# A change to a kernel

A Trainium2 kernel in raw Bass. Each change is traced through the code before it is run; then its result is given, and at the end why.

## The inputs

From the reference program:

~~~python
kernel_name = 'mk_early_fusion_d1_tok_img1024_r4_8d2848'
~~~

The reference program's inputs, by name, type and shape:

~~~text
x: float32 [16, 3, 96, 96]
txt: float32 [16, 128, 256]
L0_tok_W: float32 [768, 256]
L0_tok_b: float32 [256]
L0_tok_cls_token: float32 [1, 1, 256]
L0_attn_W_qkv: float32 [768, 256]
L0_attn_W_o: float32 [256, 256]
L0_ffn_router_w: float32 [256, 8]
L0_ffn_w1: float32 [8, 256, 1024]
L0_ffn_b1: float32 [8, 1024]
L0_ffn_w2: float32 [8, 1024, 256]
L0_ffn_b2: float32 [8, 256]
L0_ffn_gamma: float32 [8, 256]
L0_ffn_beta: float32 [8, 256]
~~~

## The kernel

This version passes the check below. Parts that the changes do not touch are left out, as marked.

~~~python
from contextlib import ExitStack
import numpy as np
import concourse.bass as bass
from concourse import mybir
F32 = mybir.dt.float32
F16 = mybir.dt.float16
BF16 = mybir.dt.bfloat16
I32 = mybir.dt.int32
U32 = mybir.dt.uint32
ALU = mybir.AluOpType
ACT = mybir.ActivationFunctionType
AX = mybir.AxisListType
P = 128
# ... lines 14 to 16 left out
KP = CH * PATCH * PATCH // P
D = 256
KD = D // P
TXT = 128
S = 1 + NPATCH + TXT
SR = S + 1
TAIL = S - P
HEAD = 1 + NPATCH
NH, DK = 16, 16
PAIRS = NH // 2
# ... lines 27 to 35 stand in the diff
LN1_EPS = 1e-5
MOE_EPS = 1e-6
MSCALE = 16.0
TAIL_UNITS = [(0, 3, 3), (6, 1, 1)]
ST_UNITS = [(0, 3), (3, 3), (6, 2)]
SLOT = 64
def wait_apart(eng, sem, value, stood):
    if not isinstance(value, int):
        value = eng.to_reg(value)
    eng.wait_ge(stood, 1)
    eng.wait_ge(sem, value)
class Chain:
    def __init__(self, eng, sem, base, stood=None):
        self.eng, self.sem, self.base, self.stood, self.n = eng, sem, base, stood, 0
    def __call__(self, ins, alone=False):
        self.n += 1
        ins.then_inc(self.sem, 1)
        if alone:
            wait_apart(self.eng, self.sem, self.base + self.n, self.stood)
        else:
            self.eng.wait_ge(self.sem, self.base + self.n)
def stage_attention(nc, a, wts):
    W1H, W1L, W2H, W2L = wts
    with ExitStack() as ctx:
        sb = lambda n, s, d: ctx.enter_context(nc.sbuf_tensor(n, s, d))
        ps = lambda n, s, d=F32: ctx.enter_context(nc.psum_tensor(n, s, d))
        sem = lambda n: ctx.enter_context(nc.semaphore(n))
        ident = sb("ident", [P, P], F32)
        ident_h = sb("ident_h", [P, P], F16)
# ... lines 65 to 72 left out
        wq_h = sb("wq_h", [P, KD, 3 * D], F16)
# ... lines 74 to 77 left out
        mhalf = sb("mhalf", [P, 2, 1], F32)
# ... lines 79 to 84 left out
        xh = sb("xh", [P, KD, 2 * P], F16)
        xl = sb("xl", [P, KD, 2 * P], F16)
# ... lines 87 to 92 left out
        QA = sb("QA", [P, 2, PAIRS, SR], F16)
# ... lines 94 to 100 left out
        PH = sb("PH", [P, 2, PAIRS, S], F16)
        PL = PT[:, :, :, :].rearrange("p a j t -> p (a j t)").bitcast(F16)\
# ... lines 103 to 159 left out
        def await_(eng, name, value):
            if isinstance(value, int) and value <= 0:
                return
            eng.wait_ge(s[name], value)
# ... lines 164 to 176 left out
        def _(sp):
# ... lines 178 to 184 left out
            def load_rows(dst, b, landed):
                sp.dma_start(dst[0:1, 0, :], a["cls"].rearrange("a b d -> (a b) d")).then_inc(landed, 16)
                sp.dma_start(dst[1:HEAD, 0, :], a["pe_rows"][bass.ds(b * NPATCH, NPATCH), :]).then_inc(landed, 16)
                sp.dma_start(dst[HEAD:P, 0, :], txt[bass.ds(b * TXT, P - HEAD), :]).then_inc(landed, 16)
                sp.dma_start(dst[0:TAIL, 1, :], txt[bass.ds(b * TXT + P - HEAD, TAIL), :]).then_inc(landed, 16)
            def load_w1(b):
                sp.dma_start(stg[:, :].rearrange("p (a f) -> p a f", a=1),
                             a["w1"].rearrange("e (k p) f -> p (e k) f", p=P)[:, bass.ds(b, 1), :]).then_inc(s["wst"], 16)
            def load_w2(b):
                sp.dma_start(stg[:, :].rearrange("p (a f) -> p a f", a=4),
                             a["w2"].rearrange("e (k p) f -> p (e k) f", p=P)[:, bass.ds(b * 4, 4), :]).then_inc(s["wst"], 16)
            def move_maxima(b, par):
                sp.wait_ge(s["mt_ok"], 2 * b + 2)
                rows = QA[48:113:64, par]
                sp.dma_start(rows[:, :, 0:P], mT_m[:, :]).then_inc(s["mrow"], 16)
# ... lines 200 to 203 left out
            def store_h2(b):
                sp.wait_ge(s["h2_ok"], b + 1)
                sp.dma_start(a["h2_rows"][bass.ds(b * S, P), :], HR[:, 0, :]).then_inc(s["h2_out"], 16)
                sp.dma_start(a["h2_rows"][bass.ds(b * S + P, TAIL), :], HR[0:TAIL, 1, :]).then_inc(s["h2_out"], 16)
# ... lines 208 to 214 left out
            def one(b, par):
                if there(b + 1):
                    await_(sp, "xn_ok", b + 1)
                    load_rows(H, b + 1, s["h_in"])
                if there(b) and there(b - 1):
                    await_(sp, "wlo", 2 * b)
# ... lines 221 to 223 left out
                if there(b - 2):
# ... lines 225 to 227 left out
                    await_(sp, "x2_ok", normed)
                    await_(sp, "h2_out", stored)
                    load_rows(HR, b - 2, s["hr_in"])
                if there(b):
                    await_(sp, "wlo", 2 * b + 1)
# ... lines 233 to 238 left out
        def _(pool):
# ... lines 240 to 254 left out
            def rsqrt(ve, rs, done, wanted, b):
                pool.wait_ge(s[wanted], b + 1)
                nc.gpsimd.tensor_tensor(rs[:, :, :], ve[:, :, :], mhalf[:, :, :], ALU.pow).then_inc(s[done], 1)
            def rope(b):
                pool.wait_ge(s["rt_ok"], 3 * b + 3)
                await_(pool, "hi_ok", 4 * b)
                nc.gpsimd.tensor_tensor(rt1[:, :, :], rt1[:, :, :], rt2[:, :, :], ALU.add).then_inc(s["rope_ok"], 1)
            def lows(b):
                pool.wait_ge(s["hi_ok"], 4 * b + 4)
                r = rt1[:, :, :].rearrange("p a (q h d) -> p a q h d", q=2, h=NH)
                for q, slot in ((0, 2), (1, 1)):
                    nc.gpsimd.tensor_tensor(blk[:, :, q, :, slot * DK:(slot + 1) * DK], r[:, :, q],
                                            blk[:, :, q, :, 0:DK], ALU.subtract).then_inc(s["lo_ok"], 1)
# ... lines 268 to 279 left out
            def weights_low(b):
                pool.wait_ge(s["ph_ok"], 3 * b + 2)
                nc.gpsimd.tensor_tensor(PL[:, 1], PT[:, 1], PH[:, 1], ALU.subtract).then_inc(s["pl_odd_ok"], 1)
                pool.wait_ge(s["ph_ok"], 3 * b + 3)
                nc.gpsimd.tensor_tensor(PLt[0:TAIL], PTt[0:TAIL], PHt[0:TAIL], ALU.subtract).then_inc(s["pl_odd_ok"], 1)
            def gates(b):
                pool.wait_ge(s["ed_ok"], b + 1)
                await_(pool, "scattered", 64 * b)
                nc.gpsimd.tensor_tensor(e1[:, :, :], ed[:, :, :], consts[:, 0:1].rearrange("p (o a) -> p o a", o=1).to_broadcast([P, 2, 1]),
                                        ALU.add).then_inc(s["gate_step"], 1)
                pool.wait_ge(s["gate_step"], 4 * b + 1)
                nc.gpsimd.tensor_tensor(XR[:, :, 0, D:D + 1], e1[:, :, :],
                                        consts[:, 1:2].rearrange("p (o a) -> p o a", o=1).to_broadcast([P, 2, 1]),
                                        ALU.pow).then_inc(s["gate_step"], 1)
                pool.wait_ge(s["gate_step"], 4 * b + 2)
                nc.gpsimd.tensor_tensor(XR[:, :, 1, D:D + 1], XR[:, :, 0, D:D + 1], ed[:, :, :], ALU.mult).then_inc(s["gate_step"], 1)
                step = consts[:, 2:3].rearrange("p (o a) -> p o a", o=1).to_broadcast([P, 2, 2])
                nc.gpsimd.tensor_tensor(dest[:, :, :], dest[:, :, :], step, ALU.add).then_inc(s["gate_step"], 1)
                pool.wait_ge(s["gate_step"], 4 * b + 4)
                nc.gpsimd.tensor_tensor(XR[:, :, :, D + 1:D + 2].rearrange("p a c o -> p a (c o)"), dest[:, :, :],
                                        consts[:, 3:4].rearrange("p (o a) -> p o a", o=1).to_broadcast([P, 2, 2]), ALU.add).then_inc(s["row_ok"], 1)
            def scatter(b):
# ... lines 302 to 304 left out
                for half, n in ((0, P), (1, TAIL)):
                    for c in range(2):
                        nc.gpsimd.indirect_dma_start(
                            out=a["slots"], out_offset=bass.IndirectOffsetOnAxis(ap=slotu[0:n, half, c:c + 1], axis=0),
                            in_=XR[0:n, half, c, :], in_offset=None).then_inc(s["scattered"], 16)
# ... lines 310 to 330 left out
        def _(act):
            act.dma_start(pw, a["tok_w"].rearrange("(k p) d -> p k d", p=P)).then_inc(s["tokw_in"], 16)
            act.dma_start(pb, a["tok_b"].rearrange("(a d) -> a d", a=1).to_broadcast([P, D])).then_inc(s["tokb_in"], 16)
# ... lines 334 to 336 left out
            nc.scalar.activation(wq_h[:, :, :], wq32, ACT.Copy, scale=WSCALE).then_inc(s["wcv"], 1)
            nc.scalar.activation(wo_h[:, :, :], wo32, ACT.Copy, scale=WSCALE).then_inc(s["wcv"], 1)
            act.wait_ge(s["cleared"], 1)
            act.wait_ge(s["wcv"], 4)
            def x_high(b):
                act.wait_ge(s["xT_ps"], b + 1)
                nc.scalar.activation(xh[:, :, :], A6[:, :].rearrange("p (k t) -> p k t", k=KD), ACT.Copy).then_inc(s["xh_ok"], 1)
            def v_copy(b, par):
                act.wait_ge(s["v_ps"], b + 1)
                await_(act, "pv_ps", b - 1)
                nc.scalar.activation(VH[:, par, :, :, 0:DK], A6[:, :].rearrange("p (a h d) -> p a h d", a=2, h=NH),
                                     ACT.Copy, scale=VSCALE / WSCALE).then_inc(s["v_ok"], 1)
            def highs(b):
                act.wait_ge(s["rope_ok"], b + 1)
                await_(act, "qa_ps", 4 * b)
                r = rt1[:, :, :].rearrange("p a (q h d) -> p a q h d", q=2, h=NH)
                for q, slot in ((0, 0), (1, 0), (0, 1), (1, 2)):
                    nc.scalar.activation(blk[:, :, q, :, slot * DK:(slot + 1) * DK], r[:, :, q], ACT.Copy).then_inc(s["hi_ok"], 1)
# ... lines 355 to 430 left out
        def _(dve):
# ... lines 432 to 468 left out
            def rotate(b):
# ... lines 470 to 473 left out
                def table(v, which):
# ... lines 475 to 482 left out
            def maxima(b):
# ... lines 484 to 490 left out
                for c0, (a0, n, gap) in zip((0, 6), TAIL_UNITS):
                    for odd in range(2):
                        u += 1
                        dve.wait_ge(s["s_ps"], 8 * b + u)
                        nc.vector.tensor_reduce(mx_t[:, c0 + odd * n:c0 + odd * n + n],
                                                AS[odd][:, 0:n * S].rearrange("p (j t) -> p j t", j=n), AX.X, ALU.max).then_inc(s["s_max"], 1)
            def weights_low(b):
                dve.wait_ge(s["ph_ok"], 3 * b + 1)
                nc.vector.tensor_tensor(PL[:, 0], PT[:, 0], PH[:, 0], ALU.subtract).then_inc(s["pl_ok"], 1)
            def v_low(b, par):
                dve.wait_ge(s["v_ok"], b + 1)
                nc.vector.scalar_tensor_tensor(out=VL[:, par, :, :, 0:DK], in0=A6[:, :].rearrange("p (a h d) -> p a h d", a=2, h=NH),
                                               scalar=VSCALE / WSCALE, in1=VH[:, par, :, :, 0:DK],
                                               op0=ALU.mult, op1=ALU.subtract).then_inc(s["vl_ok"], 1)
            def maxima_turned(b):
                dve.wait_ge(s["mt_ps"], b + 1)
                nc.vector.tensor_scalar(mT_m[:, :], AS[0][0:2 * PAIRS, 0:P], -1.0 / MSCALE, None, ALU.mult).then_inc(s["mt_ok"], 1)
                nc.vector.tensor_scalar(mT_t[:, :], AS[0][0:8, P:2 * P], -1.0 / MSCALE, None, ALU.mult).then_inc(s["mt_ok"], 1)
            def w_low(b, which):
                dve.wait_ge(s["whi"], 2 * b + which + 1)
                n, high, low = ((1, W1H, W1L), (4, W2H, W2L))[which]
                nc.vector.scalar_tensor_tensor(out=low[:, bass.ds(b * n, n), :], in0=stg[:, :].rearrange("p (a f) -> p a f", a=n),
                                               scalar=WSCALE, in1=high[:, bass.ds(b * n, n), :],
                                               op0=ALU.mult, op1=ALU.subtract).then_inc(s["wlo"], 1)
            RS = 11
            def o_norm(b):
                dve.wait_ge(s["pv_ps"], b + 1)
                await_(dve, "ot_ps", b)
# ... lines 519 to 522 left out
                for half, n in ((0, P), (1, TAIL)):
                    nc.vector.tensor_tensor(On[0:n, half, :].rearrange("p (h d) -> p h d", h=NH), sums[half][0:n, :, 0:DK],
                                            rec[0:n, half, :].rearrange("p (h a) -> p h a", a=1).to_broadcast([n, NH, DK]),
                                            ALU.mult).then_inc(s["on_ok"], 1)
            def o_low(b):
                dve.wait_ge(s["oh_ok"], b + 1)
                nc.vector.tensor_tensor(ol, A7[:, :].rearrange("p (k t) -> p k t", k=KD), oh,
                                        ALU.subtract).then_inc(s["ol_ok"], 1)
            def residual(b, link):
                dve.wait_ge(s["pj_ps"], b + 1)
                dve.wait_ge(s["hr_in"], 64 * b + 64)
                nc.vector.scalar_tensor_tensor(out=HR[:, :, :], in0=A7[:, :].rearrange("p (a t) -> p a t", a=2),
                                               scalar=1.0 / WSCALE, in1=HR[:, :, :], op0=ALU.mult, op1=ALU.add).then_inc(s["h2_ok"], 1)
                dve.wait_ge(s["h2_ok"], b + 1)
                stats(link, HR, st2, mv2, ve2).then_inc(s["ve2_ok"], 1)
            def norm2_apply(b):
                await_(dve, "scattered", 64 * b)
                dve.wait_ge(s["rs2_ok"], b + 1)
                normed(HR, mv2, rs2, XR[:, :, 0, 0:D]).then_inc(s["x2_ok"], 1)
            def choose(b, link):
# ... lines 543 to 549 left out
                nc.vector.tensor_tensor(df[:, :, :], m8[:, :, 1:2], m8[:, :, 0:1], ALU.subtract).then_inc(s["df_ok"], 1)
# ... lines 551 to 608 left out
            nc.vector.tensor_copy(a["total"][:, :], run[:, 0, :])
        @block.tensor
        def _(pe):
            mm = nc.tensor.matmul
# ... lines 613 to 632 left out
            def x_turn(b):
                pe.wait_ge(s["xn_ok"], b + 1)
                await_(pe, "vl_ok", b)
                turn(A6, xn, "xT_ps")
            def project_qk(b, half):
                if half == 0:
                    pe.wait_ge(s["xl_ok"], b + 1)
                    await_(pe, "qa_ev", 4 * b)
# ... lines 641 to 665 left out
            def wait_bank(b, u):
                await_(pe, "s_max", 8 * b + (u - 2))
            def scores(b, par):
                pe.wait_ge(s["qa_ev"], 4 * b + 4)
                await_(pe, "mt_ok", 2 * b)
                u = 0
                for r in range(2):
                    for odd in range(2):
# ... lines 674 to 678 left out
                        rows = slice(64 * odd, 64 * odd + 64)
# ... lines 680 to 683 left out
                for a0, n, gap in TAIL_UNITS:
                    for odd in range(2):
# ... lines 686 to 690 left out
                        rows = slice(64 * odd, 64 * odd + 64)
# ... lines 692 to 697 left out
            def maxima_turn(b):
                pe.wait_ge(s["s_max"], 8 * b + 8)
                nc.tensor.transpose(AS[0][0:2 * PAIRS, 0:P], mx_m[:, :, :].rearrange("p a j -> p (a j)"), ident[:, :])
                nc.tensor.transpose(AS[0][0:8, P:2 * P], mx_t[:, :], ident[:, :]).then_inc(s["mt_ps"], 1)
            def scores_turned(b, par, units):
                for u in units:
                    odd = u % 2
                    rows = slice(64 * odd, 64 * odd + 64)
                    if u >= 2:
                        wait_apart(pe, s["exp_ok"], 8 * b + u - 1, s["cleared"])
                    elif u == 0:
                        await_(pe, "on_ok", 4 * b)
# ... lines 710 to 720 left out
            def values(b, par):
                w = DK + 1
                pe.wait_ge(s["vl_ok"], b + 1)
                for odd in range(2):
                    pe.wait_ge(*((s["pl_ok"], b + 1), (s["pl_odd_ok"], 2 * b + 1))[odd])
                    for h in range(odd, NH, 2):
                        wh, wl = PH[:, odd, h // 2, 0:P], PL[:, odd, h // 2, 0:P]
# ... lines 728 to 743 left out
            def o_turn(b):
                pe.wait_ge(s["on_ok"], 4 * b + 4)
                await_(pe, "slot_ok", b)
# ... lines 747 to 772 left out
            def one(b, par):
# ... lines 774 to 799 left out
                if there(b - 1):
                    scores(b - 1, 1 - par)
                if there(b - 3):
                    logits(b - 3)
                if there(b - 1):
                    maxima_turn(b - 1)
                if there(b - 2):
                    values(b - 2, par)
                    values_tail(b - 2, par)
                if there(b - 3):
# ... lines 810 to 815 stand in the diff
        sb = lambda n, s, d: ctx.enter_context(nc.sbuf_tensor(n, s, d))
        sem = lambda n: ctx.enter_context(nc.semaphore(n))
        ident = sb("ident2", [P, P], F32)
        ones = sb("ones2", [P, P], F32)
        gam = sb("gam", [P, E, D], F32)
        bet = sb("bet", [P, E, D], F32)
        b2s = sb("b2s", [P, E, D], F32)
        b1s = sb("b1s", [P, E * KF], F32)
        pad = sb("pad", [P, XROW], F32)
        tc_ = sb("tc_", [1, TILES * E + E], F32)
        ctot = sb("ctot", [P, E], F32)
        ni = sb("ni", [1, 2, E], I32)
        ntf = sb("ntf", [1, E], F32)
        cum = sb("cum", [1, E], F32)
        gap = sb("gap", [1, E], F32)
        ge = sb("ge", [1, TILES, E], F32)
        gp = sb("gp", [1, TILES, E], F32)
# ... lines 833 to 862 stand in the diff
        block = ctx.enter_context(nc.Block())
        def rounds(eng, one):
            for t in range(RING):
                one(t, t)
            with eng.Fori(1, TILES // RING) as g:
                for c in range(RING):
                    one(g * RING + c, c)
            for t in range(TILES // RING * RING, TILES + 3):
                one(t, t % RING)
        def there(t):
            return not isinstance(t, int) or 0 <= t < TILES
        def await_(eng, sem_, value):
            if isinstance(value, int) and value <= 0:
                return
            eng.wait_ge(sem_, value)
        def expert_of(eng, t):
# ... lines 879 to 894 stand in the diff
            def load(t, c):
                row = sp.value_load(table[0:1, bass.ds(t + TILES, 1)], min_val=0, max_val=E * REG)
                free = t - (RING - 1)
                if not isinstance(t, int):
                    free = sp.to_reg(free)
# ... lines 900 to 906 stand in the diff
            rounds(sp, one)
        @block.tensor
# ... lines 909 to 934 stand in the diff
                    ins.then_inc(s["h_ps"], 1)
# ... lines 936 to 949 stand in the diff
            def one(t, c):
                before = (c - 1) % RING
                if there(t - 1) and (before not in expert or c == 0):
                    expert[before] = expert_of(pe, t - 1)
                if there(t):
                    expert[c] = expert_of(pe, t)
                if there(t) and there(t + 1):
                    turn(t + 1, (c + 1) % RING)
                if there(t):
                    up(t, c, expert[c])
                if there(t - 1):
                    down(t - 1, before, expert[before])
            rounds(pe, one)
        @block.scalar
        def _(act):
            act.wait_ge(s["c_in"], 16 * 4)
            for dst, n in ((b2s, "b2"), (gam, "gamma"), (bet, "beta")):
                act.dma_start(dst[:, :, :].rearrange("p e d -> p (e d)"),
                              a[n].rearrange("(o e) d -> o (e d)", o=1).to_broadcast([P, E * D])).then_inc(s["params_in"], 16)
            act.wait_ge(s["tab"], 1)
# ... lines 970 to 999 stand in the diff
            link = Chain(dve, s["setup_step"], 0)
# ... lines 1001 to 1015 stand in the diff
            link(nc.vector.tensor_tensor(gp[:, :, :], ge[:, :, :],
# ... lines 1017 to 1023 stand in the diff
                ins = nc.vector.tensor_tensor(tf[:, j, :], tf[:, j, :], tf[:, 2, :], ALU.mult)
            link(ins)
            link(nc.vector.tensor_scalar(tf[:, 2, :], tf[:, 2, :], -float(E * REG), float(E * REG), ALU.mult, ALU.add))
            link(nc.vector.tensor_tensor(tf[:, 1, :], tf[:, 1, :], tf[:, 2, :], ALU.add))
            link(nc.vector.tensor_tensor(zf[:, :], ctot[0:1, :], tc_[:, TILES * E:], ALU.add))
            nc.vector.tensor_copy(table[:, 0:2 * TILES], tf[:, 0:2, :].rearrange("o a t -> o (a t)"))
            nc.vector.tensor_copy(table[:, 2 * TILES:], zf[:, :]).then_inc(s["tab"], 1)
# ... lines 1031 to 1067 stand in the diff
                link = Chain(dve, s["norm_step2"], (t - 2) * CH, s["tab"])
                c2 = (c - 2) % RING
                if there(t) and there(t + 1):
                    x_low(t + 1, (c + 1) % RING)
# ... lines 1072 to 1111 stand in the diff
                if there(t - 2):
                    rsqrt(t - 2)
                if there(t - 3):
                    scatter(t - 3, (c - 3) % RING)
# ... lines 1116 to 1123 stand in the diff
    NCH = 11
    RC = ROWS // NCH
    with ExitStack() as ctx:
        sb = lambda n, s, d: ctx.enter_context(nc.sbuf_tensor(n, s, d))
        sem = lambda n: ctx.enter_context(nc.semaphore(n))
        h = sb("hc", [PR, ROWS, D], F32)
        y = sb("yc", [PR, ROWS, 2, D], F32)
        s_in = [sem(f"c_in{i}") for i in range(NCH)]
        sum_ok = sem("sum_ok")
        half_ok = sem("half_ok")
        out_done = sem("out_done")
        block = ctx.enter_context(nc.Block())
        hv = a["h2_rows"].rearrange("(p r) d -> p r d", p=PR)
        yv = a["y_rows"].rearrange("(p r c) d -> p r c d", p=PR, c=2)
        ov = a["out"].rearrange("b s d -> (b s) d").rearrange("(p r) d -> p r d", p=PR)
        @block.sync
        def _(sp):
            for i in range(NCH):
                r = slice(i * RC, (i + 1) * RC)
# ... lines 1143 to 1145 left out
        def _(dve):
            for i in range(NCH):
                r = slice(i * RC, (i + 1) * RC)
                dve.wait_ge(s_in[i], 32)
                nc.vector.tensor_tensor(h[:, r, :], h[:, r, :], y[:, r, 0, :], ALU.add).then_inc(half_ok, 1)
                dve.wait_ge(half_ok, i + 1)
                nc.vector.tensor_tensor(h[:, r, :], h[:, r, :], y[:, r, 1, :], ALU.add).then_inc(sum_ok, 1)
        @block.scalar
        def _(act):
            for i in range(NCH):
                r = slice(i * RC, (i + 1) * RC)
# ... lines 1157 to 1159 left out
def build(nc, a):
    with ExitStack() as ctx:
        a["total"] = ctx.enter_context(nc.sbuf_tensor("total", [P, E], F32))
# ... lines 1163 to 1165 left out
                   sb("W2H", [P, E * KF, D]), sb("W2L", [P, E * KF, D]))
# ... lines 1167 to 1169 left out
def constants():
# ... lines 1171 to 1188 left out
    st = np.zeros_like(ct)
    for half, n in ((0, P), (1, TAIL)):
# ... lines 1191 to 1196 left out
    c["upper"] = bf16_bits(np.triu(np.ones((P, P), np.float32), 1))
    c["ones_b"] = bf16_bits(np.ones((P, 2)))
    r = np.zeros((P, 24), np.float32)
    r[:, 0:E] = np.arange(E)
    r[:, 8:16] = np.arange(E) * REG
    r[TAIL:, 17] = 100.0
    for half in range(2):
# ... lines 1204 to 1206 left out
    pad = np.zeros((P, XROW), np.float32)
    pad[:, D + 1] = 1.0e6
    c["pad"] = pad
    t = np.zeros((1, TILES * E + E), np.float32)
    t[0, :TILES * E] = np.repeat(np.arange(TILES), E)
    t[0, TILES * E:] = np.arange(E) * REG
    c["tile_c"] = t
    return c
def kernel(**inputs):
    import numpy as _np
    import concourse.bacc as _bacc
    from concourse import mybir as _mybir
# ... lines 1219 to 1221 left out
    arrays = {
        "patch_t": x.transpose(1, 3, 5, 0, 2, 4).reshape(CH * PATCH * PATCH, NB * NPATCH),
        "txt": g["txt"], "tok_w": g["L0_tok_W"], "tok_b": g["L0_tok_b"], "cls": g["L0_tok_cls_token"],
        "wqkv_t": g["L0_attn_W_qkv"].T, "wo_t": g["L0_attn_W_o"].T, "router": g["L0_ffn_router_w"],
        "w1": g["L0_ffn_w1"], "w2": g["L0_ffn_w2"], "b2": g["L0_ffn_b2"],
        "b1_t": g["L0_ffn_b1"].reshape(E, KF, P).transpose(2, 0, 1).reshape(P, E * KF),
        "gamma": g["L0_ffn_gamma"], "beta": g["L0_ffn_beta"],
    }
    arrays.update(constants())
    arrays = {n: _np.ascontiguousarray(v) for n, v in arrays.items()}
    nc = _bacc.Bacc("TRN2", target_bir_lowering=False, num_devices=1)
    a = {n: nc.dram_tensor("in_" + n, v.shape, _mybir.dt.from_np(v.dtype), kind="ExternalInput").ap() for n, v in arrays.items()}
# ... lines 1234 to 1240 stand in the diff
    return r.results[0]["out_0"]
~~~

## The check

Each version is built for the chip and then run in the instruction-level simulator with its race detector on. The run must end, and the outputs must be finite and agree with the reference within bounds. A version can fail by a data race, a semaphore race, a deadlock, NaN or inf, wrong values, a read of memory that it has not written, or a refusal by the build. The simulator fills memory that was never written with NaN and refuses most reads of bytes that still belong to an earlier tile.

## Change 1, to the kernel above

~~~diff
--- before.py
+++ after.py
@@ -27,9 +27,10 @@
 E, FF = 8, 1024
 KF = FF // P
 N = NB * S
-REG = N + P
+TR = 2 * P
+REG = N + TR
 XROW = D + 2
-TILES = (2 * N + E * (P - 1)) // P
+TILES = (2 * N + E * (TR - 1)) // TR
 WSCALE = 64.0
 VSCALE = 8.0
 NEG = -1.0e30
@@ -810,6 +811,7 @@
                     ranks(b - 3)
             rounds(pe, one)
 RING = 4
+FB = 2
 def stage_experts(nc, a, wts):
     W1H, W1L, W2H, W2L = wts
     with ExitStack() as ctx:
@@ -833,30 +835,29 @@
         tf = sb("tf", [1, 3, TILES], F32)
         zf = sb("zf", [1, E], F32)
         table = sb("table", [1, 2 * TILES + E], I32)
-        X = sb("X", [P, RING, XROW], F32)
-        gd = sb("gd", [P, RING, 2], F32)
-        xh = sb("xh2", [P, 2, KD, P], F16)
-        xl = sb("xl2", [P, 2, KD, P], F16)
-        hf = sb("hf", [P, 2, KF, P], F32)
-        hh = sb("hh", [P, 2, KF, P], F16)
-        hl = sb("hl", [P, 2, KF, P], F16)
-        xb = sb("xb", [P, 2, D], F32)
-        r = sb("r", [P, D], F32)
-        st = sb("st", [P, 6], F32)
-        mv = sb("mv", [P, 2], F32)
-        rs = sb("rs", [P, 1], F32)
-        rg = sb("rg", [P, 1], F32)
-        ve = sb("ve", [P, 1], F32)
-        mhalf = sb("mhalf2", [P, 1], F32)
-        nrm = sb("nrm", [P, D], F32)
-        y1 = sb("y1", [P, D], F32)
-        y = sb("y", [P, 2, D], F32)
-        du = sb("du", [P, 2, 1], U32)
-        XT = [ctx.enter_context(nc.psum_tensor(f"XT{i}", [P, 512], F32)) for i in range(2)]
-        HP = [ctx.enter_context(nc.psum_tensor(f"HP{i}", [P, 4, P], F32)) for i in range(4)]
-        OP = [ctx.enter_context(nc.psum_tensor(f"OP{i}", [P, 512], F32)) for i in range(2)]
+        X = sb("X", [P, RING, 2, XROW], F32)
+        gd = sb("gd", [P, RING, 2, 2], F32)
+        xh = sb("xh2", [P, 2, KD, TR], F16)
+        xl = sb("xl2", [P, 2, KD, TR], F16)
+        hf = sb("hf", [P, KF, TR], F32)
+        hh = sb("hh", [P, 2, KF, TR], F16)
+        hl = sb("hl", [P, 2, KF, TR], F16)
+        xb = sb("xb", [P, 2, 2, D], F32)
+        r = sb("r", [P, 2, D], F32)
+        st = sb("st", [P, 2, 6], F32)
+        mv = sb("mv", [P, 2, 2], F32)
+        rs = sb("rs", [P, 2, 1], F32)
+        rg = sb("rg", [P, 2, 1], F32)
+        ve = sb("ve", [P, 2, 1], F32)
+        mhalf = sb("mhalf2", [P, 2, 1], F32)
+        nrm = sb("nrm", [P, 2, D], F32)
+        y = sb("y", [P, 2, 2, D], F32)
+        du = sb("du", [P, 2, 2, 1], U32)
+        XT = [ctx.enter_context(nc.psum_tensor(f"XT{i}", [P, KD, TR], F32)) for i in range(2)]
+        HP = [ctx.enter_context(nc.psum_tensor(f"HP{i}", [P, FB, TR], F32)) for i in range(KF // FB)]
+        OP = [ctx.enter_context(nc.psum_tensor(f"OP{i}", [P, 2, D], F32)) for i in range(2)]
         names = ("ve_ok rs_ok half_ok c_in params_in tab tot_ps pad_ok pads xt_ps xh_ok xl_ok gd_ok h_ps h_ok hh_ok hl_ok o_ps xb_ok r_ok "
-                 "setup_step norm_step2 nrm_ok y1_ok y_ok y_out0 y_out1").split()
+                 "setup_step norm_step2 nrm_ok scaled_ok y_ok y_out0 y_out1").split()
         s = {n: sem(n) for n in names}
         x_in = [sem(f"x_in_{i}") for i in range(RING)]
         y_out = [s["y_out0"], s["y_out1"]]
@@ -879,16 +880,19 @@
             return eng.value_load(table[0:1, bass.ds(t, 1)], min_val=0, max_val=E - 1)
         def x_arrived(eng, t, c):
             eng.wait_ge(x_in[c], 16 * (t // RING + 1) if isinstance(t, int) else (t + (RING - c)) * (16 // RING))
+        def two_halves(rows):
+            return rows.rearrange("(h p) c -> p h c", p=P)
+        pads = pad[:, :].rearrange("p (h c) -> p h c", h=1).to_broadcast([P, 2, XROW])
         def store_pads(eng, experts):
             for e in experts:
-                z = eng.value_load(table[0:1, 2 * TILES + e:2 * TILES + e + 1], min_val=0, max_val=E * REG - P)
-                eng.dma_start(a["slots"][bass.ds(z, P), :], pad[:, :]).then_inc(s["pads"], 16)
+                z = eng.value_load(table[0:1, 2 * TILES + e:2 * TILES + e + 1], min_val=0, max_val=E * REG - TR)
+                eng.dma_start(two_halves(a["slots"][bass.ds(z, TR), :]), pads).then_inc(s["pads"], 16)
         @block.sync
         def _(sp):
             for dst, n in ((tc_, "tile_c"), (ident, "ident"), (b1s, "b1_t"), (pad, "pad")):
                 sp.dma_start(dst[:, :], a[n]).then_inc(s["c_in"], 16)
             sp.wait_ge(s["c_in"], 16 * 4)
-            sp.dma_start(a["slots"][E * REG:E * REG + P, :], pad[:, :]).then_inc(s["pads"], 16)
+            sp.dma_start(two_halves(a["slots"][E * REG:E * REG + TR, :]), pads).then_inc(s["pads"], 16)
             sp.wait_ge(s["tab"], 1)
             store_pads(sp, range(E // 2))
             sp.wait_ge(s["pads"], 16 * (E + 1))
@@ -900,7 +904,7 @@
                 await_(sp, s["xt_ps"], free)
                 await_(sp, s["gd_ok"], free)
                 await_(sp, s["xb_ok"], free)
-                sp.dma_start(X[:, c, :], a["slots"][bass.ds(row, P), :]).then_inc(x_in[c], 16)
+                sp.dma_start(X[:, c], two_halves(a["slots"][bass.ds(row, TR), :])).then_inc(x_in[c], 16)
             def one(t, c):
                 if there(t):
                     load(t, c)
@@ -909,26 +913,27 @@
         def _(pe):
             mm = nc.tensor.matmul
             pe.wait_ge(s["pad_ok"], 1)
-            mm(XT[0][:, 0:E], ones[:, :], a["total"][:, :], start=True, stop=True).then_inc(s["tot_ps"], 1)
+            mm(XT[0][:, 0, 0:E], ones[:, :], a["total"][:, :], start=True, stop=True).then_inc(s["tot_ps"], 1)
             pe.wait_ge(s["c_in"], 16 * 4)
             pe.wait_ge(s["tab"], 1)
             def turn(t, c):
                 x_arrived(pe, t, c)
                 await_(pe, s["xl_ok"], t - 1)
                 for k in range(KD):
-                    ins = nc.tensor.transpose(XT[c % 2][:, k * P:(k + 1) * P], X[:, c, k * P:(k + 1) * P], ident[:, :])
+                    for half in range(2):
+                        ins = nc.tensor.transpose(XT[c % 2][:, k, half * P:(half + 1) * P], X[:, c, half, k * P:(k + 1) * P], ident[:, :])
                 ins.then_inc(s["xt_ps"], 1)
             def up(t, c, e):
                 par = c % 2
                 pe.wait_ge(s["xl_ok"], t + 1)
-                for hb in range(2):
-                    await_(pe, s["h_ok"], (t - 2) * 2 + hb + 1)
-                    for f in range(4):
+                for bank in range(KF // FB):
+                    await_(pe, s["h_ok"], (t - 1) * (KF // FB) + bank + 1)
+                    for f in range(FB):
                         for k in range(KD):
-                            off = k * FF + (hb * 4 + f) * P
+                            off = k * FF + (bank * FB + f) * P
                             wh = W1H[:, :, :].rearrange("p a f -> p (a f)")[:, bass.ds(e * (KD * FF) + off, P)]
                             wl = W1L[:, :, :].rearrange("p a f -> p (a f)")[:, bass.ds(e * (KD * FF) + off, P)]
-                            out = HP[par * 2 + hb][:, f, :]
+                            out = HP[bank][:, f, :]
                             mm(out, wh, xh[:, par, k, :], start=(k == 0), stop=False)
                             mm(out, wh, xl[:, par, k, :], start=False, stop=False)
                             ins = mm(out, wl, xh[:, par, k, :], start=False, stop=(k == KD - 1))
@@ -936,14 +941,16 @@
             def down(t, c, e):
                 par = c % 2
                 await_(pe, s["r_ok"], t - 1)
-                for f in range(KF):
-                    if f % 4 == 0:
-                        pe.wait_ge(s["hl_ok"], 2 * t + f // 4 + 1)
-                    wh = W2H[:, :, :].rearrange("p a f -> p (a f)")[:, bass.ds(e * (KF * D) + f * D, D)]
-                    wl = W2L[:, :, :].rearrange("p a f -> p (a f)")[:, bass.ds(e * (KF * D) + f * D, D)]
-                    mm(OP[par][:, 0:D], hh[:, par, f, :], wh, start=(f == 0), stop=False)
-                    mm(OP[par][:, 0:D], hh[:, par, f, :], wl, start=False, stop=False)
-                    ins = mm(OP[par][:, 0:D], hl[:, par, f, :], wh, start=False, stop=(f == KF - 1))
+                for half in range(2):
+                    rows = slice(half * P, (half + 1) * P)
+                    for f in range(KF):
+                        if half == 0 and f % FB == 0:
+                            pe.wait_ge(s["hl_ok"], (KF // FB) * t + f // FB + 1)
+                        wh = W2H[:, :, :].rearrange("p a f -> p (a f)")[:, bass.ds(e * (KF * D) + f * D, D)]
+                        wl = W2L[:, :, :].rearrange("p a f -> p (a f)")[:, bass.ds(e * (KF * D) + f * D, D)]
+                        mm(OP[par][:, half, :], hh[:, par, f, rows], wh, start=(f == 0), stop=False)
+                        mm(OP[par][:, half, :], hh[:, par, f, rows], wl, start=False, stop=False)
+                        ins = mm(OP[par][:, half, :], hl[:, par, f, rows], wh, start=False, stop=(f == KF - 1))
                 ins.then_inc(s["o_ps"], 1)
             turn(0, 0)
             expert = {}
@@ -970,30 +977,31 @@
             store_pads(act, range(E // 2, E))
             def x_high(t, c):
                 act.wait_ge(s["xt_ps"], t + 1)
-                await_(act, s["h_ps"], 2 * (t - 1))
-                nc.scalar.activation(xh[:, c % 2], XT[c % 2][:, 0:D].rearrange("p (k t) -> p k t", k=KD), ACT.Copy).then_inc(s["xh_ok"], 1)
-            def gelu(t, c, hb, e):
-                act.wait_ge(s["h_ps"], 2 * t + hb + 1)
-                await_(act, s["hl_ok"], (t - 2) * 2 + hb + 1)
-                par = c % 2
-                for f in range(4):
-                    ins = nc.scalar.activation(hf[:, par, hb * 4 + f, :], HP[par * 2 + hb][:, f, :], ACT.Gelu,
-                                               bias=b1s[:, bass.ds(e * KF + (hb * 4 + f), 1)], scale=1.0 / WSCALE)
+                await_(act, s["h_ps"], (KF // FB) * (t - 1))
+                nc.scalar.activation(xh[:, c % 2], XT[c % 2][:, :, :], ACT.Copy).then_inc(s["xh_ok"], 1)
+            def gelu(t, c, bank, e):
+                n = (KF // FB) * t + bank + 1
+                act.wait_ge(s["h_ps"], n)
+                await_(act, s["hl_ok"], n - KF // FB)
+                for f in range(FB):
+                    ins = nc.scalar.activation(hf[:, bank * FB + f, :], HP[bank][:, f, :], ACT.Gelu,
+                                               bias=b1s[:, bass.ds(e * KF + (bank * FB + f), 1)], scale=1.0 / WSCALE)
                 ins.then_inc(s["h_ok"], 1)
-            def gelu_high(t, c, hb):
-                await_(act, s["o_ps"], t - 1)
-                act.wait_ge(s["h_ok"], 2 * t + hb + 1)
-                f = slice(4 * hb, 4 * hb + 4)
-                nc.scalar.activation(hh[:, c % 2, f, :], hf[:, c % 2, f, :], ACT.Copy).then_inc(s["hh_ok"], 1)
+            def gelu_high(t, c, bank):
+                if bank == 0:
+                    await_(act, s["o_ps"], t - 1)
+                act.wait_ge(s["h_ok"], (KF // FB) * t + bank + 1)
+                f = slice(FB * bank, FB * bank + FB)
+                nc.scalar.activation(hh[:, c % 2, f, :], hf[:, f, :], ACT.Copy).then_inc(s["hh_ok"], 1)
             x_high(0, 0)
             def one(t, c):
                 if there(t) and there(t + 1):
                     x_high(t + 1, (c + 1) % RING)
                 if there(t):
                     e = expert_of(act, t)
-                    for hb in range(2):
-                        gelu(t, c, hb, e)
-                        gelu_high(t, c, hb)
+                    for bank in range(KF // FB):
+                        gelu(t, c, bank, e)
+                        gelu_high(t, c, bank)
             rounds(act, one)
         @block.vector
         def _(dve):
@@ -1001,15 +1009,15 @@
             nc.vector.memset(ones[:, :], 1.0).then_inc(s["pad_ok"], 1)
             dve.wait_ge(s["c_in"], 16 * 4)
             dve.wait_ge(s["tot_ps"], 1)
-            link(nc.vector.tensor_copy(ctot[:, :], XT[0][:, 0:E]))
-            link(nc.vector.tensor_scalar(ntf[:, :], ctot[0:1, :], float(P - 1), None, ALU.add))
+            link(nc.vector.tensor_copy(ctot[:, :], XT[0][:, 0, 0:E]))
+            link(nc.vector.tensor_scalar(ntf[:, :], ctot[0:1, :], float(TR - 1), None, ALU.add))
             link(nc.vector.tensor_copy(ni[:, 0, :], ntf[:, :]))
-            link(nc.vector.tensor_single_scalar(ni[:, 1, :], ni[:, 0, :], 7, ALU.arith_shift_right))
+            link(nc.vector.tensor_single_scalar(ni[:, 1, :], ni[:, 0, :], TR.bit_length() - 1, ALU.arith_shift_right))
             link(nc.vector.tensor_copy(ntf[:, :], ni[:, 1, :]))
             link(nc.vector.tensor_copy(cum[:, 0:1], ntf[:, 0:1]))
             for e in range(1, E):
                 link(nc.vector.tensor_tensor(cum[:, e:e + 1], cum[:, e - 1:e], ntf[:, e:e + 1], ALU.add))
-            link(nc.vector.tensor_scalar(gap[:, :], ntf[:, :], -float(P), float(REG), ALU.mult, ALU.add))
+            link(nc.vector.tensor_scalar(gap[:, :], ntf[:, :], -float(TR), float(REG), ALU.mult, ALU.add))
             tn = tc_[:, 0:TILES * E].rearrange("o (t e) -> o t e", e=E)
             link(nc.vector.tensor_tensor(ge[:, :, :], tn, cum[:, :].rearrange("o (a e) -> o a e", a=1).to_broadcast([1, TILES, E]),
                                          ALU.is_ge))
@@ -1017,7 +1025,7 @@
                                          gap[:, :].rearrange("o (a e) -> o a e", a=1).to_broadcast([1, TILES, E]), ALU.mult))
             link(nc.vector.tensor_reduce(tf[:, 0, :], ge[:, :, :], AX.X, ALU.add))
             link(nc.vector.tensor_reduce(tf[:, 1, :], gp[:, :, :], AX.X, ALU.add))
-            link(nc.vector.scalar_tensor_tensor(out=tf[:, 1, :], in0=tn[:, :, 0], scalar=float(P), in1=tf[:, 1, :],
+            link(nc.vector.scalar_tensor_tensor(out=tf[:, 1, :], in0=tn[:, :, 0], scalar=float(TR), in1=tf[:, 1, :],
                                                 op0=ALU.mult, op1=ALU.add))
             link(nc.vector.tensor_scalar(tf[:, 2, :], tf[:, 0, :], float(E) - 0.5, None, ALU.is_lt))
             for j in range(2):
@@ -1031,37 +1039,48 @@
             dve.wait_ge(s["tab"], 1)
             def x_low(t, c):
                 dve.wait_ge(s["xh_ok"], t + 1)
-                nc.vector.tensor_tensor(xl[:, c % 2], XT[c % 2][:, 0:D].rearrange("p (k t) -> p k t", k=KD), xh[:, c % 2],
+                nc.vector.tensor_tensor(xl[:, c % 2], XT[c % 2][:, :, :], xh[:, c % 2],
                                         ALU.subtract).then_inc(s["xl_ok"], 1)
                 x_arrived(dve, t, c)
                 await_(dve, s["y_ok"], t - (RING - 1))
-                nc.vector.tensor_copy(gd[:, c, :], X[:, c, D:D + 2]).then_inc(s["gd_ok"], 1)
-            def gelu_low(t, c, hb):
-                f = slice(4 * hb, 4 * hb + 4)
-                dve.wait_ge(s["hh_ok"], 2 * t + hb + 1)
-                nc.vector.tensor_tensor(hl[:, c % 2, f, :], hf[:, c % 2, f, :], hh[:, c % 2, f, :], ALU.subtract).then_inc(s["hl_ok"], 1)
+                nc.vector.tensor_copy(gd[:, c], X[:, c, :, D:D + 2]).then_inc(s["gd_ok"], 1)
+            def gelu_low(t, c, banks):
+                for bank in banks:
+                    f = slice(FB * bank, FB * bank + FB)
+                    dve.wait_ge(s["hh_ok"], (KF // FB) * t + bank + 1)
+                    nc.vector.tensor_tensor(hl[:, c % 2, f, :], hf[:, f, :], hh[:, c % 2, f, :], ALU.subtract).then_inc(s["hl_ok"], 1)
             CH = 3
             def residual(t, c, link):
                 dve.wait_ge(s["o_ps"], t + 1)
                 dve.wait_ge(s["xb_ok"], t + 1)
-                nc.vector.scalar_tensor_tensor(out=r[:, :], in0=OP[c % 2][:, 0:D], scalar=1.0 / WSCALE, in1=xb[:, c % 2, :],
+                nc.vector.scalar_tensor_tensor(out=r[:, :, :], in0=OP[c % 2][:, :, :], scalar=1.0 / WSCALE, in1=xb[:, c % 2],
                                                op0=ALU.mult, op1=ALU.add).then_inc(s["r_ok"], 1)
                 dve.wait_ge(s["r_ok"], t + 1)
-                link(nc.vector.bn_stats(st[:, :], r[:, :]), alone=True)
-                link(nc.vector.bn_aggr(mv[:, :], st[:, :]))
-                nc.vector.tensor_scalar(ve[:, :], mv[:, 1:2], MOE_EPS, None, ALU.add).then_inc(s["ve_ok"], 1)
+                for half in range(2):
+                    ins = nc.vector.bn_stats(st[:, half, :], r[:, half, :])
+                link(ins, alone=True)
+                for half in range(2):
+                    ins = nc.vector.bn_aggr(mv[:, half, :], st[:, half, :])
+                link(ins)
+                nc.vector.tensor_scalar(ve[:, :, :], mv[:, :, 1:2], MOE_EPS, None, ALU.add).then_inc(s["ve_ok"], 1)
             def normed(t, c, link):
                 dve.wait_ge(s["rs_ok"], t + 1)
-                link(nc.vector.tensor_tensor(rg[:, :], rs[:, :], gd[:, c, 0:1], ALU.mult))
-                await_(dve, s["y1_ok"], t)
-                nc.vector.tensor_scalar(nrm[:, :], r[:, :], mv[:, 0:1], rg[:, :], ALU.subtract, ALU.mult).then_inc(s["nrm_ok"], 1)
-                await_(dve, y_out[c % 2], 16 * (t // 2) if isinstance(t, int) else (t - c % 2) * 8)
-                nc.vector.tensor_copy(du[:, c % 2, :], gd[:, c, 1:2])
+                link(nc.vector.tensor_tensor(rg[:, :, :], rs[:, :, :], gd[:, c, :, 0:1], ALU.mult))
+                await_(dve, s["y_ok"], t)
+                for half in range(2):
+                    ins = nc.vector.tensor_scalar(nrm[:, half, :], r[:, half, :], mv[:, half, 0:1], rg[:, half, :],
+                                                  ALU.subtract, ALU.mult)
+                ins.then_inc(s["nrm_ok"], 1)
+                await_(dve, y_out[c % 2], 32 * (t // 2) if isinstance(t, int) else (t - c % 2) * 16)
+                nc.vector.tensor_copy(du[:, c % 2], gd[:, c, :, 1:2])
             def shifted(t, c):
                 e = expert_of(dve, t)
-                dve.wait_ge(s["y1_ok"], t + 1)
-                nc.vector.scalar_tensor_tensor(out=y[:, c % 2, :], in0=bet[:, :, :].rearrange("p e d -> p (e d)")[:, bass.ds(e * D, D)],
-                                               scalar=gd[:, c, 0:1], in1=y1[:, :], op0=ALU.mult, op1=ALU.add).then_inc(s["y_ok"], 1)
+                dve.wait_ge(s["scaled_ok"], t + 1)
+                for half in range(2):
+                    ins = nc.vector.scalar_tensor_tensor(out=y[:, c % 2, half, :],
+                                                         in0=bet[:, :, :].rearrange("p e d -> p (e d)")[:, bass.ds(e * D, D)],
+                                                         scalar=gd[:, c, half, 0:1], in1=nrm[:, half, :], op0=ALU.mult, op1=ALU.add)
+                ins.then_inc(s["y_ok"], 1)
             dve.wait_ge(s["params_in"], 16 * 3)
             x_low(0, 0)
             def one(t, c):
@@ -1072,40 +1091,41 @@
                 if there(t - 2):
                     residual(t - 2, c2, link)
                 if there(t):
-                    gelu_low(t, c, 0)
+                    gelu_low(t, c, (0, 1))
                 if there(t - 2):
                     normed(t - 2, c2, link)
                 if there(t):
-                    gelu_low(t, c, 1)
+                    gelu_low(t, c, (2, 3))
                 if there(t - 2):
                     shifted(t - 2, c2)
             rounds(dve, one)
         @block.gpsimd
         def _(pool):
-            nc.gpsimd.memset(mhalf[:, :], -0.5).then_inc(s["half_ok"], 1)
+            nc.gpsimd.memset(mhalf[:, :, :], -0.5).then_inc(s["half_ok"], 1)
             pool.wait_ge(s["half_ok"], 1)
             pool.wait_ge(s["tab"], 1)
             pool.wait_ge(s["params_in"], 16 * 3)
+            def of_expert(table_, e):
+                row = table_[:, :, :].rearrange("p e d -> p (e d)")[:, bass.ds(e * D, D)]
+                return row.rearrange("p (h d) -> p h d", h=1).to_broadcast([P, 2, D])
             def biased(t, c):
                 e = expert_of(pool, t)
                 x_arrived(pool, t, c)
                 await_(pool, s["r_ok"], t - 1)
-                nc.gpsimd.tensor_tensor(xb[:, c % 2, :], X[:, c, 0:D], b2s[:, :, :].rearrange("p e d -> p (e d)")[:, bass.ds(e * D, D)],
-                                        ALU.add).then_inc(s["xb_ok"], 1)
+                nc.gpsimd.tensor_tensor(xb[:, c % 2], X[:, c, :, 0:D], of_expert(b2s, e), ALU.add).then_inc(s["xb_ok"], 1)
             def rsqrt(t):
                 pool.wait_ge(s["ve_ok"], t + 1)
-                nc.gpsimd.tensor_tensor(rs[:, :], ve[:, :], mhalf[:, :], ALU.pow).then_inc(s["rs_ok"], 1)
+                nc.gpsimd.tensor_tensor(rs[:, :, :], ve[:, :, :], mhalf[:, :, :], ALU.pow).then_inc(s["rs_ok"], 1)
             def scatter(t, c):
                 wait_apart(pool, s["y_ok"], t + 1, s["tab"])
-                nc.gpsimd.indirect_dma_start(
-                    out=a["y_rows"], out_offset=bass.IndirectOffsetOnAxis(ap=du[:, c % 2, :], axis=0),
-                    in_=y[:, c % 2, :], in_offset=None, bounds_check=2 * N - 1, oob_is_err=False).then_inc(y_out[c % 2], 16)
+                for half in range(2):
+                    nc.gpsimd.indirect_dma_start(
+                        out=a["y_rows"], out_offset=bass.IndirectOffsetOnAxis(ap=du[:, c % 2, half, :], axis=0),
+                        in_=y[:, c % 2, half, :], in_offset=None, bounds_check=2 * N - 1, oob_is_err=False).then_inc(y_out[c % 2], 16)
             def scaled(t):
                 e = expert_of(pool, t)
                 pool.wait_ge(s["nrm_ok"], t + 1)
-                await_(pool, s["y_ok"], t)
-                nc.gpsimd.tensor_tensor(y1[:, :], nrm[:, :], gam[:, :, :].rearrange("p e d -> p (e d)")[:, bass.ds(e * D, D)],
-                                        ALU.mult).then_inc(s["y1_ok"], 1)
+                nc.gpsimd.tensor_tensor(nrm[:, :, :], nrm[:, :, :], of_expert(gam, e), ALU.mult).then_inc(s["scaled_ok"], 1)
             def one(t, c):
                 if there(t):
                     biased(t, c)
@@ -1116,8 +1136,8 @@
                 if there(t - 2):
                     scaled(t - 2)
             rounds(pool, one)
-            pool.wait_ge(y_out[0], 16 * ((TILES + 1) // 2))
-            pool.wait_ge(y_out[1], 16 * (TILES // 2))
+            pool.wait_ge(y_out[0], 32 * ((TILES + 1) // 2))
+            pool.wait_ge(y_out[1], 32 * (TILES // 2))
 def stage_combine(nc, a):
     PR = 120
     ROWS = N // PR
@@ -1234,7 +1254,7 @@
     a["out"] = nc.dram_tensor("out_0", (NB, S, D), _mybir.dt.float32, kind="ExternalOutput").ap()
     a["pe_rows"] = nc.dram_tensor("pe_rows", (NB * NPATCH, D), _mybir.dt.float32).ap()
     a["h2_rows"] = nc.dram_tensor("h2_rows", (N, D), _mybir.dt.float32).ap()
-    a["slots"] = nc.dram_tensor("slots", (E * REG + P, XROW), _mybir.dt.float32).ap()
+    a["slots"] = nc.dram_tensor("slots", (E * REG + TR, XROW), _mybir.dt.float32).ap()
     a["y_rows"] = nc.dram_tensor("y_rows", (2 * N, D), _mybir.dt.float32).ap()
     build(nc, a)
     r = _run(nc, [{"in_" + n: v for n, v in arrays.items()}], core_ids=[0])
~~~

### Trace

1. The diff in order.
   - Constants: `TR` = 256, new `REG` and `TILES`; `FB = 2`.
   - Buffers: `X`, `gd`, `xh`, `xl`, `hh`, `hl`, `xb`, `r`, `y`, `du` double; `hf` loses its parity; `y1` goes; `XT`, `HP`, `OP` are reshaped; `scaled_ok` replaces `y1_ok`.
   - SP: pads and loads cover 256 rows through `two_halves`.
   - PE: `turn` does 4 transposes, `up` walks 4 banks, `down` walks 2 halves.
   - ACT: `gelu` and `gelu_high` run per bank.
   - DVE: table arithmetic with `TR`, `gelu_low` over bank lists, per-half statistics, `normed`, `shifted`.
   - Pool: `of_expert` broadcast, two scatters per tile, `scaled` in place, final counts of 32.
   - DRAM: `slots` has `E * REG + TR` rows.

2. Sizes. `load_w1(b)` takes one of E*KD = 16 rows per b and `load_w2(b)` four of 64, so NB = 16 is consistent. The combine stage needs N divisible by 120*11 = 1320, and three score blocks of S must fit 512 columns; S = 165 and N = 2640 fit. Then REG = 2896 and TILES = (5280+2040)//256 = 28. The lines that define NB and NPATCH, and so give S its value, are left out, so these are inferred values.

3. SBUF is close enough to add. Resident: W1H, W1L, W2H, W2L at 32768 each = 131072, plus `total` 32. Stage: ident and ones 1024, gam/bet/b2s 24576, b1s 256, pad 1032, tc_ 928, ctot/ni/ntf/cum/gap 192, ge and gp 1792, tf 336, zf 32, table 256, giving 30424. Then X 8256, gd 64, xh and xl 4096, hf 8192, hh and hl 16384, xb 4096, r 2048, small statistics 96, nrm 2048, y 4096, du 16, giving 79816. The total is 210920. The Trainium skill's SBUF page gives about 208 KiB usable, 212992. About 2 KiB remain, enough for rounding small tensors to 32 bytes. It fits, narrowly.

4. PSUM: `XT` is 2*256*4 = 2048 bytes, `HP` is 2*256*4 = 2048, `OP` is 2*256*4 = 2048. 2+4+2 = 8 banks, exactly all. Each matmul output in `up` and `down` is 256 columns within one bank.

5. Does a second `start` in a bank damage an open group? In `up`, f=0 finishes k=0,1 before f=1 starts. In `down`, half 0 finishes f=0..7 before half 1 starts. The Trainium skill's PSUM page says a first matmul clears bits for the bank, not data, so finished sums stay. Closed.

6. `HP` is now single-buffered per bank. `up(t)` waits `h_ok` at `(t-1)*4+bank+1`. For t=0 this is at most 0 for bank 3 (-4+3+1 = 0), so every wait is skipped. At t=1, bank 0 waits 1, which is gelu(0,0). At t=27, bank 3 waits 108, gelu(26,3). PE never writes a bank that ACT still reads.

7. `hf` without parity: can `gelu(t,bank)` overwrite data still read? It waits `hl_ok` at n-4; for t=5, bank 2: n = 23, wait 19 = 4*4+3, the low part of tile 4 bank 2. DVE reached it only after `hh_ok` for the same bank, so both readers have finished.

8. `hh` and `hl` keep parity. `gelu_high(t, 0)` waits `o_ps >= t-1`, which is down(t-2). Banks 1 to 3 follow on the same engine, behind that wait. `gelu_low` waits on `hh_ok`, which follows it. `down` waits all four `hl_ok` values during half 0, so half 1 needs none.

9. `xh`: `x_high(t+1)` waits `h_ps >= 4*t`, so up(t-1), the last user of that parity, is complete. `XT`: `turn(t+1)` waits `xl_ok >= t`, the readers of tile t-1. `XT[0]` used for totals is read before `tab`, which PE awaits.

10. Table: count+255, shifted right by `TR.bit_length() - 1` = 8. The gap is REG-256n, and the row is 256t plus gaps. For an expert with 257 rows: 512>>8 = 2 tiles. The sum of the ceilings is at most (5280+2040)/256, hence 28 tiles suffice. Dead tiles read row E*REG, 256 rows, inside `slots`. Pad start at most 7*REG+N = E*REG-TR, matching `max_val`. Each last tile ends before z+256, so no row is unwritten. Pads count 1+4+4 = 9 DMAs, and the wait 16*(E+1) stands.

11. Row mapping: `two_halves` puts row h*128+p at partition p, half h. The destination `X[:, c]` takes partitions from dim 0. `turn` places half h in columns h*128 onward, and `down` uses `rows` of that half as stationary columns. `OP[par][:, half]`, `xb`, `gd`, `y` and `du` use the same half. The values line up.

12. `X` slot reuse: load(t) waits the three counters at t-3, so PE, DVE and Pool have read tile t-4. `gd` reuse in x_low(t) waits `y_ok >= t-3`, covering shifted(t-4), its last reader.

13. Statistics: do unincremented half 0 instructions escape? The skill calls VectorE's queue strict FIFO, and each later half increments before the wait. `bn_stats` for both halves completes before `bn_aggr`, then `link` waits again before `ve`. Links per tile are stats, aggr, rg = 3 = CH. For t'=10 the base is 30 and they reach 33. No drift.

14. `nrm` in place: normed(t) increments `nrm_ok`, Pool waits t+1 and writes the same elements, then `scaled_ok`; DVE waits t+1 before `shifted`. Could normed(t+1) overtake Pool? It awaits `y_ok >= t+1`, after shifted(t), which followed scaled(t). The dropped Pool wait on `y_ok` protected `y1`, which no longer exists. Both Pool operands are SBUF with a zero-step broadcast, and no PSUM is involved.

15. Scatter: two increments of 16 per tile. normed(4) waits `y_out[0]` at 32*2 = 64, the four DMAs of tiles 0 and 2. In the loop, t=9 odd: (9-1)*16 = 128 = 32*4, tiles 1,3,5,7. scatter(9) comes only after shifted(9), so no later increment can fill the count. The end waits 32*14 on each parity, all scatters.

16. Deadlock over one round: DVE iteration t needs x_high(t+1), thus turn(t+1) and up(t-1). PE reaches turn(t+1) after down(t-2), needing hl(t-2) and residual(t-4), both from DVE iteration t-2. DVE's banks 2,3 come after normed(t-2), which needs Pool's rsqrt(t-2). Pool reaches that after biased(t), which needs r_ok t-1 from residual(t-2), issued earlier. scaled(t-2) comes after scatter(t-3), needing shifted(t-3) from the previous iteration. No cycle; t=28..30 drain the remainder.

17. Forecast: no fault found. The riskiest access is the single-buffered `hf`, closed by `await_(act, s["hl_ok"], n - KF // FB)`. The remaining risk is the narrow SBUF margin and left-out lines that may depend on sizes. A pass is expected.

Verdict before the run: it passes the check (chance of passing: 88 in 100).

### Result

The version deadlocked.

~~~text
DeadlockException: Deadlock detected!
simulate(): machine quiescent with 6 timeline(s) still parked — deadlock:
  The program has branches, so an instruction said to be still to come may never run.
  Core 0: PE is stuck at I-6682 (EventSemaphore, just before kernel.py:924): x_in_0 (Sem201) is 112 and must be >= 128. Everything found on this core that adds to it has run; SP I-4600 (DMACopy, kernel.py:907) is the last in program order.
  Core 0: PL is stuck at I-9447 (FusedRegOps, just before kernel.py:1115): r_ok (Sem193) is 25 and must be >= 26. DVE I-8128 (TensorScalarPtr, kernel.py:1056) adds 1 on each pass of its loop, and DVE is stuck in that loop at I-8349; 5 more instructions would add to it.
  Core 0: SP is stuck at I-8926 (EventSemaphore, just before kernel.py:1163): barrier_Pool_Activation_PE_DVE_SP_release (Sem97) is 0 and must be >= 1. PL I-8929 (EventSemaphore) would add 4, but comes 46 instructions after I-9447, where PL is stuck; 1 more instruction would add to it.
  Core 0: ACT is stuck at I-7817 (RegisterAlu, just before kernel.py:981): xt_ps (Sem183) is 28 and must be >= 29. PE I-5763 (Matmult, kernel.py:924) adds 1 on each pass of its loop, and PE is stuck in that loop at I-6682; 3 more instructions would add to it.
  Core 0: DVE is stuck at I-8349 (TensorTensor, kernel.py:1042): xh_ok (Sem184) is 28 and must be >= 29. ACT I-7500 (Activation, kernel.py:981) adds 1 on each pass of its loop, and ACT is stuck in that loop at I-7817; 3 more instructions would add to it.
~~~

## Trying a fix

PE waits in `turn` for x_in_0 >= 128 while it is 112. On ring slot 0 the wait is (t + 4) * 4, so this is tile 28. With TILES 28, as inferred in the trace, SP loads tiles 0 to 27, seven of them on slot 0: 112. `rounds` loops over g = 1 to 6, t = 4 to 27, and `there` calls every register-held t + 1 present. The last pass therefore looks ahead to tile 28 in `turn`, `x_high` and `x_low`; ACT wants xt_ps 29 and DVE wants xh_ok 29, both at 28. DVE stops before `residual(25)`, leaving r_ok at 25 for Pool. The new `TILES` line set it off: the old 49 left tile 48 to the plain tail. The last tile must run with an integer t. `rounds` serves every engine, so its two bounds cure all three look-aheads.

~~~diff
--- before.py
+++ after.py
@@ -866,8 +866,8 @@
             for t in range(RING):
                 one(t, t)
-            with eng.Fori(1, TILES // RING) as g:
+            with eng.Fori(1, (TILES - 1) // RING) as g:
                 for c in range(RING):
                     one(g * RING + c, c)
-            for t in range(TILES // RING * RING, TILES + 3):
+            for t in range((TILES - 1) // RING * RING, TILES + 3):
                 one(t, t % RING)
         def there(t):
~~~

The loop now covers t = 4 to 23 and the tail t = 24 to 30 as integers, so `there(28)` is false and no engine asks for tile 28. The integer forms of the waits give the same counts: x_in at tile 27 is 112, y_out at tile 25 is 384. The longer tail holds more `value_load` results outside the loop, which could strain registers, and the drain and the combine stage have not yet been reached. These risks are small. Chance of passing: 91 in 100.

The patched version passed the check.

The run confirms that moving both bounds of `rounds` removes the look-ahead to tile 28, and that the drain and the combine stage complete; the patched version was not run on a chip. The patch cures the fault. It keeps the 256-row tiles and every overlap, and unrolls tiles 24 to 27. The strain on registers that the forecast feared did not stop the build. No other printed place needs the same mend.

## Why change 1 failed

The deciding rule, from the code, is that the rolled loop must not contain the last tile. `there` returns true for any symbolic t, so it can drop a look-ahead only when t is a Python integer. Before the change the count, by the same inference, was (5280 + 1016)//128 = 49, one more than a multiple of `RING`, and that remainder alone protected the look-ahead. A chip would hang as well: the wait needs a load that no instruction issues.

The trace in hindsight. Step 16 went wrong at its end: "t=28..30 drain the remainder." It looked for a circular wait among generic iterations and took the guards to work at the end of the ring. No step evaluated the guard `there` at the last trip of the loop in `rounds`, and the diff leaves both alone although `TILES` feeds both.

Step 2 had already produced 28, and dividing it by `RING` leaves no remainder, so the loop's last t is 27. From there the printed lines settle the case. Step 12 examined the loads' slot reuse without counting how many loads slot 0 receives, and step 6 evaluated t = 27 only for `up`, not for the `turn` that precedes it.

The total in step 3 and the links in step 13 hold. The absence of a cycle did not exclude a wait with no producer. The patched version changes only where the rolled loop ends and the tail begins.

To carry over. When a change alters a tile count that drives a partly rolled loop, divide it by the unroll factor and evaluate each look-ahead guard at the loop's last symbolic trip, because a guard that is always true for symbolic indices lets the look-ahead ask for a missing tile whenever it reaches past the last one, as a look-ahead of one tile does when the division is exact and the rolled loop runs to the last tile.
